# A change to a kernel

A Trainium2 kernel in raw Bass. Each change is traced through the code before it is run; then its result is given, and at the end why.

## The inputs

From the reference program:

~~~python
kernel_name = 'mk_adj_preln_d1_adj_r2_3eb7bd'
_drawn_inputs = setup_inputs
def setup_inputs(seed: int=0):
    np.random.seed(seed)
    _w = jnp.asarray
    def _rec_inputs():
        import jax
        import jax.numpy as jnp
        _gk = jax.random.key(seed)
        x = -0.0002928 + 1 * jax.random.normal(jax.random.fold_in(_gk, 1), (4096, 256), jnp.float32)
        _w = (1.0 + jnp.arange(4096, dtype=jnp.float32)) ** (-0.5)
        _w = _w / _w.mean()
        _pij = jnp.clip(0.000976562 * _w[:, None] * _w[None, :], 0.0, 1.0)
        _a = jax.random.uniform(jax.random.fold_in(_gk, 2), (4096, 4096)) < _pij
        adj = _a.astype(jnp.int32)
        return (x, adj)
    x, adj = _rec_inputs()
    def _L0_gnn_setup():
        import jax, jax.numpy as jnp
        import numpy as np
        N, D_IN, D_OUT = (4096, 256, 256)
        key = jax.random.key(seed)
        ks = jax.random.split(key, 8)
        scale_in = 1.0 / np.sqrt(D_IN)
        scale_cat = 1.0 / np.sqrt(2 * D_OUT)
        return {'x': jax.random.normal(ks[0], (N, D_IN), dtype=jnp.float32), 'adj': jax.random.randint(ks[1], (N, N), 0, 2, dtype=jnp.int32), 'W_self': jax.random.uniform(ks[2], (D_IN, D_OUT), jnp.float32, -scale_in, scale_in), 'b_self': jax.random.uniform(ks[3], (D_OUT,), jnp.float32, -scale_in, scale_in), 'W_nb': jax.random.uniform(ks[4], (D_IN, D_OUT), jnp.float32, -scale_in, scale_in), 'b_nb': jax.random.uniform(ks[5], (D_OUT,), jnp.float32, -scale_in, scale_in), 'W_comb': jax.random.uniform(ks[6], (2 * D_OUT, D_OUT), jnp.float32, -scale_cat, scale_cat), 'b_comb': jax.random.uniform(ks[7], (D_OUT,), jnp.float32, -scale_cat, scale_cat)}
    _L0_gnn_all = _L0_gnn_setup()
    _L0_gnn_in = {k: v for k, v in _L0_gnn_all.items() if k in ('W_self', 'b_self', 'W_nb', 'b_nb', 'W_comb', 'b_comb')}
    del _L0_gnn_all
    return {'x': x, 'adj': adj, 'L0_gnn_W_self': _L0_gnn_in['W_self'], 'L0_gnn_b_self': _L0_gnn_in['b_self'], 'L0_gnn_W_nb': _L0_gnn_in['W_nb'], 'L0_gnn_b_nb': _L0_gnn_in['b_nb'], 'L0_gnn_W_comb': _L0_gnn_in['W_comb'], 'L0_gnn_b_comb': _L0_gnn_in['b_comb']}
def setup_inputs(seed=0):
    import zlib
    import numpy as np
    out = dict(_drawn_inputs(seed))
    spreads = {}
    factors = {'L0_gnn_b_self': 5.977, 'L0_gnn_b_nb': 5.284, 'L0_gnn_b_comb': 3.14}
    for name, (base, spread) in spreads.items():
        noise = np.random.default_rng([zlib.crc32(name.encode()), seed]).standard_normal(out[name].shape)
        drawn = base * np.exp(spread * noise) if base else spread * noise
        out[name] = jnp.asarray(drawn.astype(out[name].dtype))
    for name, factor in factors.items():
        out[name] = (out[name] * factor).astype(out[name].dtype)
    return out
~~~

## The kernel

This version passes the check below.

~~~python
from contextlib import ExitStack
import concourse.bass as bass
from concourse import mybir
ALU = mybir.AluOpType
ACT = mybir.ActivationFunctionType
F32 = mybir.dt.float32
F16 = mybir.dt.float16
I32 = mybir.dt.int32
P = 128
EPS = 1e-5
LIMIT = 1024.0
MAGNITUDE = 0x7FFFFFFF
EXPONENT = 0x7F800000
INVERSE = 254 << 23
TINY = 1e-30
GROUP = 4
BODY = 8
MASKS = 4
RAWS = 2 * MASKS
Z_BANKS = 4
WARM_UP = 10
def gnn_kernel(nc, x, adj_t, w_self_t, w_nb_t, w_comb, b_hidden, b_comb, out):
    N, D = x.shape
    T = N // P
    KC = D // P
    HALF = T * P // 2
    DW = D + 1
    PITCH = D + 8
    x_dram = x.rearrange("(p t) d -> p t d", p=P)
    out_dram = out.rearrange("(p t) d -> p t d", p=P)
    with ExitStack() as ctx:
        def sb(name, shape, dt):
            return ctx.enter_context(nc.sbuf_tensor(name, shape, dt))
        def psum(name, shape, dt):
            return ctx.enter_context(nc.psum_tensor(name, shape, dt))
        def sem(name):
            return ctx.enter_context(nc.semaphore(name))
        x_sb = sb("x_sb", [P, T, D], F32)
        s_sb = sb("s_sb", [P, T, D], F32)
        z_hi = sb("z_hi", [P, T, PITCH], F16)
        z_lo = sb("z_lo", [P, T, D], F16)
        raw = sb("raw", [P, RAWS, HALF], I32)
        mask = sb("mask", [P, MASKS, 2 * HALF], F16)
        mask_halves = mask[:, :, :].rearrange("p s (e n) -> p (s e) n", e=2)
        w_fold = sb("w_fold", [P, KC, 2 * D], F32)
        unscale = sb("unscale", [P, D], F32)
        bias = sb("bias", [P, D], F32)
        ident = sb("ident", [P, P], F32)
        ones = sb("ones", [P, P], F32)
        h = sb("h", [P, 2, D], F32)
        h_t = sb("h_t", [P, 2, KC, P], F32)
        moments = sb("moments", [P, GROUP, 6], F32)
        mean_sum = sb("mean_sum", [P, GROUP], F32)
        mean_gap = sb("mean_gap", [P, GROUP], F32)
        square_sum = sb("square_sum", [P, GROUP], F32)
        within = sb("within", [P, GROUP], F32)
        between = sb("between", [P, GROUP], F32)
        var_eps = sb("var_eps", [P, GROUP], F32)
        std = sb("std", [P, GROUP], F32)
        r0 = sb("r0", [P, GROUP], F32)
        newton_a = sb("newton_a", [P, GROUP], F32)
        newton_b = sb("newton_b", [P, GROUP], F32)
        rstd = sb("rstd", [P, 2, GROUP], F32)
        shift = sb("shift", [P, 2, GROUP], F32)
        deg = sb("deg", [P, 1], F32)
        rdeg = sb("rdeg", [P, 1], F32)
        mean_nb = sb("mean_nb", [P, D], F32)
        pre = sb("pre", [P, D], F32)
        b_cols = sb("b_cols", [P, 2 * KC], F32)
        w_stage = mask[:, MASKS - 1, :].bitcast(F32)
        ws_t = w_stage[:, 0:KC * D].rearrange("p (c n) -> p c n", c=KC)
        wn_t = w_stage[:, KC * D:2 * KC * D].rearrange("p (c n) -> p c n", c=KC)
        wc = w_stage[:, 2 * KC * D:4 * KC * D].rearrange("p (c n) -> p c n", c=2 * KC)
        stage2 = mask[:, MASKS - 2, :].bitcast(F32)
        abs_wn = stage2[:, 0:KC * D].rearrange("p (c n) -> p c n", c=KC)
        b_wide = stage2[:, KC * D:KC * D + 2 * KC * P].rearrange("p (c n) -> p c n", c=2 * KC)
        b_comb_bc = stage2[:, 5 * D:6 * D]
        share = stage2[:, 6 * D:7 * D]
        rescale = stage2[:, 7 * D:8 * D]
        acc = [psum(f"acc{i}", [P, 512], F32) for i in range(2)]
        ps_ht = [psum(f"ps_ht{i}", [P, 512], F32) for i in range(2)]
        ps_zs = [psum(f"ps_zs{i}", [P, 512], F32) for i in range(Z_BANKS)]
        ps_wn, ps_ws = ps_zs[0:KC], ps_zs[KC:2 * KC]
        ps_colsum, ps_bias = acc
        x_landed = [sem(f"x_landed{i}") for i in range(2)]
        wn_landed = sem("wn_landed")
        ws_landed = sem("ws_landed")
        biases_landed = sem("biases_landed")
        early_landed = [sem(f"early_landed{i}") for i in range(2)]
        raw_landed = [sem(f"raw_landed{i}") for i in range(RAWS)]
        ident_zero = sem("ident_zero")
        ident_ready = sem("ident_ready")
        degree_ones_ready = sem("degree_ones_ready")
        ones_ready = sem("ones_ready")
        b_wide_ready = sem("b_wide_ready")
        wn_folded = sem("wn_folded")
        ws_folded = sem("ws_folded")
        ws_ready = sem("ws_ready")
        abs_ready = sem("abs_ready")
        colsum_ready = sem("colsum_ready")
        share_ready = sem("share_ready")
        unscale_ready = sem("unscale_ready")
        rescale_ready = sem("rescale_ready")
        bias_summed = sem("bias_summed")
        bias_ready = sem("bias_ready")
        wn_ready = sem("wn_ready")
        moments_ready = sem("moments_ready")
        sums_ready = sem("sums_ready")
        parts_ready = sem("parts_ready")
        var_ready = sem("var_ready")
        std_ready = sem("std_ready")
        r0_ready = sem("r0_ready")
        newton_a_ready = sem("newton_a_ready")
        newton_b_ready = sem("newton_b_ready")
        rstd_ready = sem("rstd_ready")
        shift_ready = sem("shift_ready")
        h_ready = sem("h_ready")
        ht_in_psum = sem("ht_in_psum")
        ht_ready = sem("ht_ready")
        zs_in_psum = sem("zs_in_psum")
        zs_copied = sem("zs_copied")
        zs_taken = sem("zs_taken")
        bias_added = sem("bias_added")
        converted = sem("converted")
        tile_summed = sem("tile_summed")
        deg_ready = sem("deg_ready")
        rdeg_ready = sem("rdeg_ready")
        acc_taken = sem("acc_taken")
        pre_ready = sem("pre_ready")
        out_ready = sem("out_ready")
        stored = sem("stored")
        def row(tensor, t):
            if isinstance(t, int):
                return tensor[:, t, :]
            return tensor[:, bass.ds(t, 1), :].rearrange("p a n -> p (a n)")
        block = ctx.enter_context(nc.Block())
        @block.sync
        def _(sp):
            def load_x(group):
                tiles = slice(group * GROUP, (group + 1) * GROUP)
                sp.dma_start(x_sb[:, tiles, :], x_dram[:, tiles, :]).then_inc(x_landed[group % 2], 16)
            wc_dram = w_comb.rearrange("(c p) n -> p c n", p=P)
            sp.dma_start(wn_t, w_nb_t.rearrange("(c p) n -> p c n", p=P)).then_inc(wn_landed, 16)
            sp.dma_start(wc[:, KC:2 * KC, :], wc_dram[:, KC:2 * KC, :]).then_inc(wn_landed, 16)
            load_x(0)
            sp.dma_start(b_cols[:, :], b_hidden).then_inc(biases_landed, 16)
            sp.dma_start(b_comb_bc, b_comb.broadcast_to([P, D])).then_inc(biases_landed, 16)
            sp.dma_start(ws_t, w_self_t.rearrange("(c p) n -> p c n", p=P)).then_inc(ws_landed, 16)
            sp.dma_start(wc[:, 0:KC, :], wc_dram[:, 0:KC, :]).then_inc(ws_landed, 16)
            load_x(1)
            for group in range(2, T // GROUP):
                sp.wait_ge(x_landed[group % 2], 16 * (group // 2))
                load_x(group)
            for half in range(RAWS):
                if half >= 2:
                    sp.wait_ge(early_landed[half % 2], 16 * (half // 2))
                sp.dma_start(raw[:, half, :], adj_t[half]).then_inc(early_landed[half % 2], 16)
            with sp.Fori(1, T // MASKS) as turn:
                for slot in range(RAWS):
                    sp.wait_ge(converted, turn * RAWS + (slot + 1 - RAWS))
                    sp.dma_start(raw[:, slot, :],
                                 adj_t[bass.ds(turn * RAWS + slot, 1)].rearrange("a p n -> p (a n)")
                                 ).then_inc(raw_landed[slot], 16)
        @block.gpsimd
        def _(pool):
            nc.gpsimd.memset(ident[:], 0.0).then_inc(ident_zero, 1)
            pool.wait_ge(ident_zero, 1)
            nc.gpsimd.affine_select(out=ident[:], in_=ident[:], compare_op=ALU.not_equal, fill=1.0, base=0,
                                    pattern=[[-1, P]], channel_multiplier=1).then_inc(ident_ready, 1)
            nc.gpsimd.memset(z_hi[:, :, D:DW], 1.0).then_inc(degree_ones_ready, 1)
            pool.wait_ge(ones_ready, 1)
            pool.wait_ge(biases_landed, 2 * 16)
            for c in range(2 * KC):
                last = nc.gpsimd.tensor_scalar(b_wide[:, c, :], ones[:], b_cols[:, c:c + 1], None, ALU.mult)
            last.then_inc(b_wide_ready, 1)
            pool.wait_ge(bias_ready, 1)
            def add_bias(t):
                pool.wait_ge(zs_copied, t + 1)
                nc.gpsimd.tensor_tensor(row(s_sb, t), row(s_sb, t), bias[:], ALU.add).then_inc(bias_added, 1)
            with pool.Fori(0, T) as t:
                add_bias(t)
        @block.scalar
        def _(act):
            def normalise(t, k):
                pair, q = k // GROUP, k % GROUP
                nc.scalar.activation(h[:, k % 2, :], row(x_sb, t), ACT.Relu, bias=shift[:, pair, q:q + 1],
                                     scale=rstd[:, pair, q:q + 1]).then_inc(h_ready, 1)
            def take_ht(t, b):
                act.wait_ge(ht_in_psum, t + 1)
                nc.scalar.copy(h_t[:, b].rearrange("p c n -> p (c n)"), ps_ht[b][:, 0:D]).then_inc(ht_ready, 1)
            def copy_zs(t, b):
                act.wait_ge(zs_in_psum, t + 1)
                nc.scalar.copy(row(z_hi, t)[:, 0:D], ps_zs[b][:, 0:D])
                nc.scalar.copy(row(s_sb, t), ps_zs[b][:, D:2 * D]).then_inc(zs_copied, 1)
            def project(turn):
                peeled = isinstance(turn, int)
                for k in range(BODY):
                    t = turn * BODY + k
                    if k % GROUP == 0:
                        group = turn * (BODY // GROUP) + k // GROUP
                        act.wait_ge(var_ready, group + 1)
                        nc.scalar.activation(std[:], var_eps[:], ACT.Sqrt).then_inc(std_ready, 1)
                        act.wait_ge(shift_ready, group + 1)
                    if not peeled or k >= 2:
                        act.wait_ge(ht_in_psum, t - 1)
                    normalise(t, k)
                    if not peeled or k >= 3:
                        act.wait_ge(zs_in_psum, t - 2)
                    if not peeled or k >= 1:
                        take_ht(t - 1, (k - 1) % 2)
                    if peeled and k == 0:
                        act.wait_ge(ws_folded, 1)
                        for c in range(KC):
                            last = nc.scalar.copy(w_fold[:, c, D:2 * D], ps_ws[c][:, 0:D])
                        last.then_inc(ws_ready, 1)
                    if not peeled or k >= 2:
                        copy_zs(t - 2, (k - 2) % Z_BANKS)
            project(0)
            with act.Fori(1, T // BODY) as turn:
                project(turn)
            act.wait_ge(zs_in_psum, T - 2)
            take_ht(T - 1, 1)
            copy_zs(T - 2, (T - 2) % Z_BANKS)
            copy_zs(T - 1, (T - 1) % Z_BANKS)
            with act.Fori(0, T // MASKS - 1) as turn:
                act.wait_ge(out_ready, (turn + 1) * MASKS)
                act.dma_start(out_dram[:, bass.ds(turn * MASKS, MASKS), :],
                              x_sb[:, bass.ds(turn * MASKS, MASKS), :]).then_inc(stored, 16)
            for t in range(T - MASKS, T):
                act.wait_ge(out_ready, t + 1)
                act.dma_start(out_dram[:, t, :], x_sb[:, t, :]).then_inc(stored, 16)
            act.wait_ge(stored, 16 * (T // MASKS - 1 + MASKS))
        @block.vector
        def _(dve):
            def variance(group):
                for q in range(GROUP):
                    last = nc.vector.bn_stats(moments[:, q, :], row(x_sb, group * GROUP + q))
                last.then_inc(moments_ready, 1)
                dve.wait_ge(moments_ready, group + 1)
                nc.vector.tensor_tensor(mean_sum[:], moments[:, :, 1], moments[:, :, 4], ALU.add)
                nc.vector.tensor_tensor(mean_gap[:], moments[:, :, 1], moments[:, :, 4], ALU.subtract)
                nc.vector.tensor_tensor(square_sum[:], moments[:, :, 2], moments[:, :, 5],
                                        ALU.add).then_inc(sums_ready, 1)
                dve.wait_ge(sums_ready, group + 1)
                nc.vector.tensor_scalar(within[:], square_sum[:], 1.0 / D, EPS, ALU.mult, ALU.add)
                nc.vector.scalar_tensor_tensor(out=between[:], in0=mean_gap[:], scalar=0.25, in1=mean_gap[:],
                                               op0=ALU.mult, op1=ALU.mult).then_inc(parts_ready, 1)
                dve.wait_ge(parts_ready, group + 1)
                nc.vector.tensor_tensor(var_eps[:], within[:], between[:], ALU.add).then_inc(var_ready, 1)
            def normaliser(group, pair, peeled):
                dve.wait_ge(std_ready, group + 1)
                nc.vector.reciprocal(r0[:], std[:]).then_inc(r0_ready, 1)
                dve.wait_ge(r0_ready, group + 1)
                nc.vector.tensor_tensor(newton_a[:], var_eps[:], r0[:], ALU.mult).then_inc(newton_a_ready, 1)
                dve.wait_ge(newton_a_ready, group + 1)
                nc.vector.scalar_tensor_tensor(out=newton_b[:], in0=newton_a[:], scalar=-0.5, in1=r0[:],
                                               op0=ALU.mult, op1=ALU.mult).then_inc(newton_b_ready, 1)
                dve.wait_ge(newton_b_ready, group + 1)
                if not peeled:
                    dve.wait_ge(h_ready, (group - 1) * GROUP)
                nc.vector.scalar_tensor_tensor(out=rstd[:, pair, :], in0=newton_b[:], scalar=1.5, in1=r0[:],
                                               op0=ALU.add, op1=ALU.mult).then_inc(rstd_ready, 1)
                dve.wait_ge(rstd_ready, group + 1)
                nc.vector.scalar_tensor_tensor(out=shift[:, pair, :], in0=mean_sum[:], scalar=-0.5,
                                               in1=rstd[:, pair, :], op0=ALU.mult,
                                               op1=ALU.mult).then_inc(shift_ready, 1)
            def low_part(group):
                for q in range(GROUP):
                    t, b = group * GROUP + q, q % Z_BANKS
                    dve.wait_ge(zs_copied, t + 1)
                    nc.vector.tensor_tensor(row(z_lo, t), ps_zs[b][:, 0:D], row(z_hi, t)[:, 0:D],
                                            ALU.subtract).then_inc(zs_taken, 1)
            def to_mask(half):
                nc.vector.tensor_scalar(row(mask_halves, half), row(raw, half), 0, None,
                                        ALU.is_gt).then_inc(converted, 1)
            nc.vector.memset(ones[:], 1.0).then_inc(ones_ready, 1)
            dve.wait_ge(x_landed[0], 16)
            variance(0)
            dve.wait_ge(wn_folded, 1)
            for c in range(KC):
                last = nc.vector.tensor_scalar(abs_wn[:, c, :].bitcast(I32), ps_wn[c][:, 0:D].bitcast(I32),
                                               MAGNITUDE, None, ALU.bitwise_and)
            last.then_inc(abs_ready, 1)
            normaliser(0, 0, True)
            dve.wait_ge(colsum_ready, 1)
            nc.vector.tensor_scalar(share, ps_colsum[:, 0:D], TINY, 1.0 / LIMIT,
                                    ALU.max, ALU.mult).then_inc(share_ready, 1)
            dve.wait_ge(share_ready, 1)
            nc.vector.tensor_scalar(unscale[:].bitcast(I32), share.bitcast(I32), EXPONENT, None,
                                    ALU.bitwise_and).then_inc(unscale_ready, 1)
            dve.wait_ge(unscale_ready, 1)
            nc.vector.tensor_scalar(rescale.bitcast(I32), unscale[:].bitcast(I32), -1.0, float(INVERSE),
                                    ALU.mult, ALU.add).then_inc(rescale_ready, 1)
            dve.wait_ge(rescale_ready, 1)
            for c in range(KC):
                last = nc.vector.tensor_tensor(w_fold[:, c, 0:D], ps_wn[c][:, 0:D], rescale, ALU.mult)
            last.then_inc(wn_ready, 1)
            dve.wait_ge(bias_summed, 1)
            nc.vector.tensor_tensor(bias[:], ps_bias[:, 0:D], b_comb_bc, ALU.add).then_inc(bias_ready, 1)
            dve.wait_ge(x_landed[1], 16)
            variance(1)
            normaliser(1, 1, True)
            low_part(0)
            dve.wait_ge(early_landed[0], 16)
            to_mask(0)
            with dve.Fori(1, T // BODY) as turn:
                dve.wait_ge(x_landed[0], turn * 16 + 16)
                variance(turn * 2)
                normaliser(turn * 2, 0, False)
                dve.wait_ge(early_landed[1], turn * 16)
                to_mask(turn * 2 - 1)
                low_part(turn * 2 - 1)
                dve.wait_ge(x_landed[1], turn * 16 + 16)
                variance(turn * 2 + 1)
                normaliser(turn * 2 + 1, 1, False)
                dve.wait_ge(early_landed[0], turn * 16 + 16)
                to_mask(turn * 2)
                low_part(turn * 2)
            low_part(T // GROUP - 1)
            dve.wait_ge(early_landed[1], 16 * RAWS // 2)
            to_mask(RAWS - 1)
            dve.wait_ge(bias_added, T)
            def finish(t, b):
                dve.wait_ge(tile_summed, t + 1)
                nc.vector.tensor_scalar(deg[:], acc[b][:, D:DW], 1.0, None, ALU.max).then_inc(deg_ready, 1)
                dve.wait_ge(deg_ready, t + 1)
                nc.vector.reciprocal(rdeg[:], deg[:]).then_inc(rdeg_ready, 1)
                dve.wait_ge(rdeg_ready, t + 1)
                nc.vector.scalar_tensor_tensor(out=mean_nb[:], in0=acc[b][:, 0:D], scalar=rdeg[:], in1=unscale[:],
                                               op0=ALU.mult, op1=ALU.mult).then_inc(acc_taken, 1)
                dve.wait_ge(acc_taken, t + 1)
                nc.vector.tensor_tensor(pre[:], mean_nb[:], row(s_sb, t), ALU.add).then_inc(pre_ready, 1)
                dve.wait_ge(pre_ready, t + 1)
                nc.vector.scalar_tensor_tensor(out=row(x_sb, t), in0=pre[:], scalar=0.0, in1=row(x_sb, t),
                                               op0=ALU.max, op1=ALU.add).then_inc(out_ready, 1)
            with dve.Fori(0, T // MASKS - 1) as turn:
                for k in range(MASKS):
                    finish(turn * MASKS + k, k % 2)
                    for slot in (2 * k, 2 * k + 1):
                        dve.wait_ge(raw_landed[slot], turn * 16 + 16)
                        to_mask(slot)
            for k in range(MASKS):
                finish(T - MASKS + k, k % 2)
        @block.tensor
        def _(pe):
            pe.wait_ge(ones_ready, 1)
            for _ in range(WARM_UP):
                nc.tensor.matmul(ps_bias[:, 0:P], ones[:], ones[:], start=True, stop=True)
            def fold(w_t, offset, target, c):
                for m in range(KC):
                    last = nc.tensor.matmul(target[c][:, 0:D], w_t[:, m, c * P:(c + 1) * P], wc[:, offset + m, :],
                                            start=(m == 0), stop=(m == KC - 1))
                return last
            pe.wait_ge(wn_landed, 2 * 16)
            for c in range(KC):
                last = fold(wn_t, KC, ps_wn, c)
            last.then_inc(wn_folded, 1)
            pe.wait_ge(ws_landed, 2 * 16)
            fold(ws_t, 0, ps_ws, 0)
            pe.wait_ge(abs_ready, 1)
            for c in range(KC):
                last = nc.tensor.matmul(ps_colsum[:, 0:D], ones[:], abs_wn[:, c, :],
                                        start=(c == 0), stop=(c == KC - 1))
            last.then_inc(colsum_ready, 1)
            fold(ws_t, 0, ps_ws, 1).then_inc(ws_folded, 1)
            pe.wait_ge(b_wide_ready, 1)
            for c in range(2 * KC):
                last = nc.tensor.matmul(ps_bias[:, 0:D], b_wide[:, c, :], wc[:, c, :],
                                        start=(c == 0), stop=(c == 2 * KC - 1))
            last.then_inc(bias_summed, 1)
            pe.wait_ge(ident_ready, 1)
            def transpose_h(t, b):
                pe.wait_ge(h_ready, t + 1)
                for c in range(KC):
                    last = nc.tensor.transpose(ps_ht[b][:, c * P:(c + 1) * P], h[:, b, c * P:(c + 1) * P], ident[:])
                last.then_inc(ht_in_psum, 1)
            def products(t, b, bank):
                pe.wait_ge(ht_ready, t + 1)
                for c in range(KC):
                    last = nc.tensor.matmul(ps_zs[bank][:, :], h_t[:, b, c, :], w_fold[:, c, :],
                                            start=(c == 0), stop=(c == KC - 1))
                last.then_inc(zs_in_psum, 1)
            def project(turn):
                peeled = isinstance(turn, int)
                for k in range(BODY):
                    t = turn * BODY + k
                    if not peeled or k >= 2:
                        pe.wait_ge(ht_ready, t - 1)
                    transpose_h(t, k % 2)
                    if peeled and k == 1:
                        pe.wait_ge(wn_ready, 1)
                        pe.wait_ge(ws_ready, 1)
                    if not peeled or k > Z_BANKS:
                        pe.wait_ge(zs_taken, t - Z_BANKS)
                    if not peeled or k >= 1:
                        products(t - 1, (k - 1) % 2, (k - 1) % Z_BANKS)
            project(0)
            with pe.Fori(1, T // BODY) as turn:
                project(turn)
            pe.wait_ge(zs_taken, T - Z_BANKS)
            products(T - 1, 1, (T - 1) % Z_BANKS)
            pe.wait_ge(degree_ones_ready, 1)
            def sum_tile(t, k):
                peeled = isinstance(t, int)
                b = k % 2
                if not peeled or k >= 2:
                    pe.wait_ge(acc_taken, t - 1)
                for j in range(T):
                    if j % (T // 2) == 0:
                        pe.wait_ge(converted, t * 2 + (1 + j // (T // 2)))
                    if peeled and k == 0 and j >= T - GROUP:
                        pe.wait_ge(zs_taken, j + 1)
                    m = mask[:, k, j * P:(j + 1) * P]
                    if j < T - 1:
                        nc.tensor.matmul(acc[b][:, 0:DW], m, z_hi[:, j, 0:DW], start=(j == 0), stop=False)
                        nc.tensor.matmul(acc[b][:, 0:D], m, z_lo[:, j, :], start=False, stop=False)
                    else:
                        nc.tensor.matmul(acc[b][:, 0:D], m, z_lo[:, j, :], start=False, stop=False)
                        nc.tensor.matmul(acc[b][:, 0:DW], m, z_hi[:, j, 0:DW], start=False,
                                         stop=True).then_inc(tile_summed, 1)
            for k in range(MASKS):
                sum_tile(k, k)
            with pe.Fori(1, T // MASKS) as turn:
                for k in range(MASKS):
                    sum_tile(turn * MASKS + k, k)
def kernel(x, adj, L0_gnn_W_self, L0_gnn_b_self, L0_gnn_W_nb, L0_gnn_b_nb, L0_gnn_W_comb, L0_gnn_b_comb):
    import numpy as np
    import concourse.bacc as bacc
    from concourse.bass_utils import run_bass_kernel_spmd
    x, adj = np.asarray(x), np.asarray(adj)
    N, D = x.shape
    T, KC = N // P, D // P
    adj_t = adj.reshape(P, T, P, 2, T // 2).transpose(1, 3, 2, 4, 0).reshape(2 * T, P, N // 2)
    columns = [np.asarray(b).reshape(KC, P).T for b in (L0_gnn_b_self, L0_gnn_b_nb)]
    arrays = {
        "x": x,
        "adj_t": adj_t,
        "w_self_t": np.asarray(L0_gnn_W_self).T,
        "w_nb_t": np.asarray(L0_gnn_W_nb).T,
        "w_comb": np.asarray(L0_gnn_W_comb),
        "b_hidden": np.concatenate(columns, axis=1),
        "b_comb": np.asarray(L0_gnn_b_comb).reshape(1, D),
    }
    arrays = {name: np.ascontiguousarray(a) for name, a in arrays.items()}
    nc = bacc.Bacc("TRN2", target_bir_lowering=False, num_devices=1)
    ins = [nc.dram_tensor(name, a.shape, mybir.dt.from_np(a.dtype), kind="ExternalInput").ap()
           for name, a in arrays.items()]
    out = nc.dram_tensor("out", (N, D), F32, kind="ExternalOutput").ap()
    gnn_kernel(nc, *ins, out)
    return run_bass_kernel_spmd(nc, [arrays], core_ids=[0]).results[0]["out"]
~~~

## The check

Each version is built for the chip and then run in the instruction-level simulator with its race detector on. The run must end, and the outputs must be finite and agree with the reference within bounds. A version can fail by a data race, a semaphore race, a deadlock, NaN or inf, wrong values, a read of memory that it has not written, or a refusal by the build. The simulator fills memory that was never written with NaN and refuses most reads of bytes that still belong to an earlier tile. The race detector takes semaphore waits and drains, with what follows from them, as order. Queue order serves between TensorE's matmuls and transposes, except in the row-tile case below; on another engine it does not order a compute instruction's write after an earlier compute instruction's read, whatever the distance. It also counts as data races, when nothing orders them, two engines on one PSUM bank and 32-partition quadrant, reads included; two matmuls from different row tiles of one tiling mode into one bank and quadrant; and two Pool instructions in which different Q7 cores both read or both write the same 16 partitions, the cores being counted from each operand's start partition. A wait on an engine's compute instruction covers its earlier compute instructions. Most reads of SBUF or PSUM bytes last written under another tensor's name are refused, padding included.

## Change 1, to the kernel above

~~~diff
--- before.py
+++ after.py
@@ -15,6 +15,7 @@
 TINY = 1e-30
 GROUP = 4
 BODY = 8
+LEVELS = 5
 MASKS = 4
 RAWS = 2 * MASKS
 Z_BANKS = 4
@@ -24,8 +25,6 @@
     T = N // P
     KC = D // P
     HALF = T * P // 2
-    DW = D + 1
-    PITCH = D + 8
     x_dram = x.rearrange("(p t) d -> p t d", p=P)
     out_dram = out.rearrange("(p t) d -> p t d", p=P)
     with ExitStack() as ctx:
@@ -37,8 +36,7 @@
             return ctx.enter_context(nc.semaphore(name))
         x_sb = sb("x_sb", [P, T, D], F32)
         s_sb = sb("s_sb", [P, T, D], F32)
-        z_hi = sb("z_hi", [P, T, PITCH], F16)
-        z_lo = sb("z_lo", [P, T, D], F16)
+        z = sb("z", [P, T, 2 * D], F16)
         raw = sb("raw", [P, RAWS, HALF], I32)
         mask = sb("mask", [P, MASKS, 2 * HALF], F16)
         mask_halves = mask[:, :, :].rearrange("p s (e n) -> p (s e) n", e=2)
@@ -47,8 +45,12 @@
         bias = sb("bias", [P, D], F32)
         ident = sb("ident", [P, P], F32)
         ones = sb("ones", [P, P], F32)
-        h = sb("h", [P, 2, D], F32)
-        h_t = sb("h_t", [P, 2, KC, P], F32)
+        ones_column = sb("ones_column", [P, 1], F16)
+        h_space = sb("h_space", [P, 4, D], F32)
+        h = h_space[:, 0:2, :]
+        h_t = h_space[:, 2:4, :].rearrange("p b (c n) -> p b c n", c=KC)
+        block_sums = h_space[:, :, :].rearrange("p b n -> p (b n)").bitcast(F16)
+        counts = sb("counts", [P, 2, P], F16)
         moments = sb("moments", [P, GROUP, 6], F32)
         mean_sum = sb("mean_sum", [P, GROUP], F32)
         mean_gap = sb("mean_gap", [P, GROUP], F32)
@@ -64,7 +66,8 @@
         shift = sb("shift", [P, 2, GROUP], F32)
         deg = sb("deg", [P, 1], F32)
         rdeg = sb("rdeg", [P, 1], F32)
-        mean_nb = sb("mean_nb", [P, D], F32)
+        low_sum = sb("low_sum", [P, D], F32)
+        whole_sum = sb("whole_sum", [P, D], F32)
         pre = sb("pre", [P, D], F32)
         b_cols = sb("b_cols", [P, 2 * KC], F32)
         w_stage = mask[:, MASKS - 1, :].bitcast(F32)
@@ -82,6 +85,7 @@
         ps_zs = [psum(f"ps_zs{i}", [P, 512], F32) for i in range(Z_BANKS)]
         ps_wn, ps_ws = ps_zs[0:KC], ps_zs[KC:2 * KC]
         ps_colsum, ps_bias = acc
+        ps_deg = ps_ht
         x_landed = [sem(f"x_landed{i}") for i in range(2)]
         wn_landed = sem("wn_landed")
         ws_landed = sem("ws_landed")
@@ -90,7 +94,6 @@
         raw_landed = [sem(f"raw_landed{i}") for i in range(RAWS)]
         ident_zero = sem("ident_zero")
         ident_ready = sem("ident_ready")
-        degree_ones_ready = sem("degree_ones_ready")
         ones_ready = sem("ones_ready")
         b_wide_ready = sem("b_wide_ready")
         wn_folded = sem("wn_folded")
@@ -123,10 +126,14 @@
         bias_added = sem("bias_added")
         converted = sem("converted")
         tile_summed = sem("tile_summed")
+        counts_step = [sem(f"counts_step{i}") for i in range(LEVELS)]
         deg_ready = sem("deg_ready")
         rdeg_ready = sem("rdeg_ready")
-        acc_taken = sem("acc_taken")
+        low_sum_ready = sem("low_sum_ready")
+        whole_sum_ready = sem("whole_sum_ready")
+        scaled_ready = sem("scaled_ready")
         pre_ready = sem("pre_ready")
+        relu_ready = sem("relu_ready")
         out_ready = sem("out_ready")
         stored = sem("stored")
         def row(tensor, t):
@@ -167,7 +174,6 @@
             pool.wait_ge(ident_zero, 1)
             nc.gpsimd.affine_select(out=ident[:], in_=ident[:], compare_op=ALU.not_equal, fill=1.0, base=0,
                                     pattern=[[-1, P]], channel_multiplier=1).then_inc(ident_ready, 1)
-            nc.gpsimd.memset(z_hi[:, :, D:DW], 1.0).then_inc(degree_ones_ready, 1)
             pool.wait_ge(ones_ready, 1)
             pool.wait_ge(biases_landed, 2 * 16)
             for c in range(2 * KC):
@@ -179,6 +185,11 @@
                 nc.gpsimd.tensor_tensor(row(s_sb, t), row(s_sb, t), bias[:], ALU.add).then_inc(bias_added, 1)
             with pool.Fori(0, T) as t:
                 add_bias(t)
+            with pool.Fori(0, T) as t:
+                pool.wait_ge(scaled_ready, t + 1)
+                nc.gpsimd.tensor_tensor(pre[:], pre[:], row(s_sb, t), ALU.add).then_inc(pre_ready, 1)
+                pool.wait_ge(relu_ready, t + 1)
+                nc.gpsimd.tensor_tensor(row(x_sb, t), row(x_sb, t), pre[:], ALU.add).then_inc(out_ready, 1)
         @block.scalar
         def _(act):
             def normalise(t, k):
@@ -190,43 +201,61 @@
                 nc.scalar.copy(h_t[:, b].rearrange("p c n -> p (c n)"), ps_ht[b][:, 0:D]).then_inc(ht_ready, 1)
             def copy_zs(t, b):
                 act.wait_ge(zs_in_psum, t + 1)
-                nc.scalar.copy(row(z_hi, t)[:, 0:D], ps_zs[b][:, 0:D])
+                nc.scalar.copy(row(z, t)[:, 0:D], ps_zs[b][:, 0:D])
                 nc.scalar.copy(row(s_sb, t), ps_zs[b][:, D:2 * D]).then_inc(zs_copied, 1)
-            def project(turn):
-                peeled = isinstance(turn, int)
-                for k in range(BODY):
-                    t = turn * BODY + k
-                    if k % GROUP == 0:
-                        group = turn * (BODY // GROUP) + k // GROUP
-                        act.wait_ge(var_ready, group + 1)
-                        nc.scalar.activation(std[:], var_eps[:], ACT.Sqrt).then_inc(std_ready, 1)
-                        act.wait_ge(shift_ready, group + 1)
-                    if not peeled or k >= 2:
-                        act.wait_ge(ht_in_psum, t - 1)
-                    normalise(t, k)
-                    if not peeled or k >= 3:
-                        act.wait_ge(zs_in_psum, t - 2)
-                    if not peeled or k >= 1:
-                        take_ht(t - 1, (k - 1) % 2)
-                    if peeled and k == 0:
-                        act.wait_ge(ws_folded, 1)
-                        for c in range(KC):
-                            last = nc.scalar.copy(w_fold[:, c, D:2 * D], ps_ws[c][:, 0:D])
-                        last.then_inc(ws_ready, 1)
-                    if not peeled or k >= 2:
-                        copy_zs(t - 2, (k - 2) % Z_BANKS)
-            project(0)
+            def deviation(group):
+                act.wait_ge(var_ready, group + 1)
+                nc.scalar.activation(std[:], var_eps[:], ACT.Sqrt).then_inc(std_ready, 1)
+            def step(t, k):
+                first = T if not isinstance(t, int) else t
+                if k % GROUP == 0:
+                    act.wait_ge(shift_ready, t + GROUP)
+                if first >= 2:
+                    act.wait_ge(ht_in_psum, t - 1)
+                normalise(t, k)
+                if first >= 3:
+                    act.wait_ge(zs_in_psum, t - 2)
+                if first >= 1:
+                    take_ht(t - 1, (k - 1) % 2)
+                if first >= 2:
+                    copy_zs(t - 2, (k - 2) % Z_BANKS)
+            deviation(0)
+            step(0, 0)
+            act.wait_ge(ws_folded, 1)
+            for c in range(KC):
+                last = nc.scalar.copy(w_fold[:, c, D:2 * D], ps_ws[c][:, 0:D])
+            last.then_inc(ws_ready, 1)
+            step(1, 1)
+            step(2, 2)
+            deviation(1)
+            for t in range(3, BODY - 1):
+                step(t, t)
             with act.Fori(1, T // BODY) as turn:
-                project(turn)
+                deviation(turn * 2)
+                step(turn * BODY - 1, BODY - 1)
+                for k in range(0, 3):
+                    step(turn * BODY + k, k)
+                deviation(turn * 2 + 1)
+                for k in range(3, BODY - 1):
+                    step(turn * BODY + k, k)
+            step(T - 1, BODY - 1)
             act.wait_ge(zs_in_psum, T - 2)
             take_ht(T - 1, 1)
             copy_zs(T - 2, (T - 2) % Z_BANKS)
             copy_zs(T - 1, (T - 1) % Z_BANKS)
+            def finish(t, b):
+                act.wait_ge(tile_summed, t + 1)
+                nc.scalar.copy(low_sum[:], acc[b][:, D:2 * D]).then_inc(low_sum_ready, 1)
+                act.wait_ge(pre_ready, t + 1)
+                nc.scalar.activation(pre[:], pre[:], ACT.Relu).then_inc(relu_ready, 1)
             with act.Fori(0, T // MASKS - 1) as turn:
+                for k in range(MASKS):
+                    finish(turn * MASKS + k, k % 2)
                 act.wait_ge(out_ready, (turn + 1) * MASKS)
                 act.dma_start(out_dram[:, bass.ds(turn * MASKS, MASKS), :],
                               x_sb[:, bass.ds(turn * MASKS, MASKS), :]).then_inc(stored, 16)
             for t in range(T - MASKS, T):
+                finish(t, t % 2)
                 act.wait_ge(out_ready, t + 1)
                 act.dma_start(out_dram[:, t, :], x_sb[:, t, :]).then_inc(stored, 16)
             act.wait_ge(stored, 16 * (T // MASKS - 1 + MASKS))
@@ -263,16 +292,15 @@
                 dve.wait_ge(rstd_ready, group + 1)
                 nc.vector.scalar_tensor_tensor(out=shift[:, pair, :], in0=mean_sum[:], scalar=-0.5,
                                                in1=rstd[:, pair, :], op0=ALU.mult,
-                                               op1=ALU.mult).then_inc(shift_ready, 1)
-            def low_part(group):
-                for q in range(GROUP):
-                    t, b = group * GROUP + q, q % Z_BANKS
-                    dve.wait_ge(zs_copied, t + 1)
-                    nc.vector.tensor_tensor(row(z_lo, t), ps_zs[b][:, 0:D], row(z_hi, t)[:, 0:D],
-                                            ALU.subtract).then_inc(zs_taken, 1)
+                                               op1=ALU.mult).then_inc(shift_ready, GROUP)
+            def low_part(t, b):
+                dve.wait_ge(zs_copied, t + 1)
+                nc.vector.tensor_tensor(row(z, t)[:, D:2 * D], ps_zs[b][:, 0:D], row(z, t)[:, 0:D],
+                                        ALU.subtract).then_inc(zs_taken, 1)
             def to_mask(half):
                 nc.vector.tensor_scalar(row(mask_halves, half), row(raw, half), 0, None,
                                         ALU.is_gt).then_inc(converted, 1)
+            nc.vector.memset(ones_column[:], 1.0)
             nc.vector.memset(ones[:], 1.0).then_inc(ones_ready, 1)
             dve.wait_ge(x_landed[0], 16)
             variance(0)
@@ -300,7 +328,8 @@
             dve.wait_ge(x_landed[1], 16)
             variance(1)
             normaliser(1, 1, True)
-            low_part(0)
+            for t in range(0, GROUP - 1):
+                low_part(t, t % Z_BANKS)
             dve.wait_ge(early_landed[0], 16)
             to_mask(0)
             with dve.Fori(1, T // BODY) as turn:
@@ -309,38 +338,57 @@
                 normaliser(turn * 2, 0, False)
                 dve.wait_ge(early_landed[1], turn * 16)
                 to_mask(turn * 2 - 1)
-                low_part(turn * 2 - 1)
+                for t in range(-GROUP - 1, -1):
+                    low_part(turn * BODY + t, t % Z_BANKS)
                 dve.wait_ge(x_landed[1], turn * 16 + 16)
                 variance(turn * 2 + 1)
                 normaliser(turn * 2 + 1, 1, False)
                 dve.wait_ge(early_landed[0], turn * 16 + 16)
                 to_mask(turn * 2)
-                low_part(turn * 2)
-            low_part(T // GROUP - 1)
+                for t in range(-1, GROUP - 1):
+                    low_part(turn * BODY + t, t % Z_BANKS)
+            for t in range(T - GROUP - 1, T):
+                low_part(t, t % Z_BANKS)
             dve.wait_ge(early_landed[1], 16 * RAWS // 2)
             to_mask(RAWS - 1)
-            dve.wait_ge(bias_added, T)
+            def count(t, k):
+                for level in range(LEVELS):
+                    width = HALF >> level
+                    if level == 0:
+                        left, right = mask[:, k, 0:HALF], mask[:, k, HALF:2 * HALF]
+                    else:
+                        dve.wait_ge(counts_step[level - 1], t + 1)
+                        left, right = block_sums[:, 0:width], block_sums[:, width:2 * width]
+                    target = block_sums[:, 0:width] if level < LEVELS - 1 else counts[:, k % 2, :]
+                    nc.vector.tensor_tensor(target, left, right, ALU.add).then_inc(counts_step[level], 1)
             def finish(t, b):
                 dve.wait_ge(tile_summed, t + 1)
-                nc.vector.tensor_scalar(deg[:], acc[b][:, D:DW], 1.0, None, ALU.max).then_inc(deg_ready, 1)
+                nc.vector.tensor_scalar(deg[:], ps_deg[b][:, 0:1], 1.0, None, ALU.max).then_inc(deg_ready, 1)
+                dve.wait_ge(low_sum_ready, t + 1)
+                nc.vector.tensor_tensor(whole_sum[:], acc[b][:, 0:D], low_sum[:], ALU.add).then_inc(whole_sum_ready, 1)
                 dve.wait_ge(deg_ready, t + 1)
                 nc.vector.reciprocal(rdeg[:], deg[:]).then_inc(rdeg_ready, 1)
                 dve.wait_ge(rdeg_ready, t + 1)
-                nc.vector.scalar_tensor_tensor(out=mean_nb[:], in0=acc[b][:, 0:D], scalar=rdeg[:], in1=unscale[:],
-                                               op0=ALU.mult, op1=ALU.mult).then_inc(acc_taken, 1)
-                dve.wait_ge(acc_taken, t + 1)
-                nc.vector.tensor_tensor(pre[:], mean_nb[:], row(s_sb, t), ALU.add).then_inc(pre_ready, 1)
-                dve.wait_ge(pre_ready, t + 1)
-                nc.vector.scalar_tensor_tensor(out=row(x_sb, t), in0=pre[:], scalar=0.0, in1=row(x_sb, t),
-                                               op0=ALU.max, op1=ALU.add).then_inc(out_ready, 1)
-            with dve.Fori(0, T // MASKS - 1) as turn:
+                dve.wait_ge(whole_sum_ready, t + 1)
+                if not isinstance(t, int) or t > 0:
+                    dve.wait_ge(out_ready, t)
+                nc.vector.scalar_tensor_tensor(out=pre[:], in0=whole_sum[:], scalar=rdeg[:], in1=unscale[:],
+                                               op0=ALU.mult, op1=ALU.mult).then_inc(scaled_ready, 1)
+            def replace(turn, k):
+                for slot in (2 * k, 2 * k + 1):
+                    dve.wait_ge(raw_landed[slot], turn * 16 + 16)
+                    to_mask(slot)
+            def main_turn(turn, last):
                 for k in range(MASKS):
-                    finish(turn * MASKS + k, k % 2)
-                    for slot in (2 * k, 2 * k + 1):
-                        dve.wait_ge(raw_landed[slot], turn * 16 + 16)
-                        to_mask(slot)
-            for k in range(MASKS):
-                finish(T - MASKS + k, k % 2)
+                    t = turn * MASKS + k
+                    count(t, k)
+                    finish(t, k % 2)
+                    if not last:
+                        replace(turn, k)
+            main_turn(0, False)
+            with dve.Fori(1, T // MASKS - 1) as turn:
+                main_turn(turn, False)
+            main_turn(T // MASKS - 1, True)
         @block.tensor
         def _(pe):
             pe.wait_ge(ones_ready, 1)
@@ -399,25 +447,21 @@
                 project(turn)
             pe.wait_ge(zs_taken, T - Z_BANKS)
             products(T - 1, 1, (T - 1) % Z_BANKS)
-            pe.wait_ge(degree_ones_ready, 1)
             def sum_tile(t, k):
                 peeled = isinstance(t, int)
                 b = k % 2
                 if not peeled or k >= 2:
-                    pe.wait_ge(acc_taken, t - 1)
+                    pe.wait_ge(scaled_ready, t - 1)
                 for j in range(T):
                     if j % (T // 2) == 0:
                         pe.wait_ge(converted, t * 2 + (1 + j // (T // 2)))
-                    if peeled and k == 0 and j >= T - GROUP:
+                    if peeled and k == 0 and j >= T - GROUP - 1:
                         pe.wait_ge(zs_taken, j + 1)
-                    m = mask[:, k, j * P:(j + 1) * P]
-                    if j < T - 1:
-                        nc.tensor.matmul(acc[b][:, 0:DW], m, z_hi[:, j, 0:DW], start=(j == 0), stop=False)
-                        nc.tensor.matmul(acc[b][:, 0:D], m, z_lo[:, j, :], start=False, stop=False)
-                    else:
-                        nc.tensor.matmul(acc[b][:, 0:D], m, z_lo[:, j, :], start=False, stop=False)
-                        nc.tensor.matmul(acc[b][:, 0:DW], m, z_hi[:, j, 0:DW], start=False,
-                                         stop=True).then_inc(tile_summed, 1)
+                    last = nc.tensor.matmul(acc[b][:, :], mask[:, k, j * P:(j + 1) * P], z[:, j, :],
+                                            start=(j == 0), stop=(j == T - 1))
+                pe.wait_ge(counts_step[LEVELS - 1], t + 1)
+                nc.tensor.matmul(ps_deg[b][:, 0:1], counts[:, b, :], ones_column[:],
+                                 start=True, stop=True).then_inc(tile_summed, 1)
             for k in range(MASKS):
                 sum_tile(k, k)
             with pe.Fori(1, T // MASKS) as turn:
~~~

### Trace

1. The hunks in order, with N=4096, D=256, T=32, KC=2, HALF=2048.
- Constants: `LEVELS = 5` is added; `DW` and `PITCH` go.
- `z` [P,32,512] F16 replaces `z_hi` and `z_lo`.
- `h` and `h_t` become views of `h_space`, which `block_sums` also covers; `ones_column` and `counts` are new.
- `mean_nb` becomes `low_sum` plus `whole_sum`; `ps_deg = ps_ht`.
- Semaphores: `degree_ones_ready` and `acc_taken` go; `counts_step[0..4]`, `low_sum_ready`, `whole_sum_ready`, `scaled_ready` and `relu_ready` arrive.
- Pool loses one memset and gains a loop over `pre` and `x_sb`.
- ACT: `deviation` and `step` replace `project`; `finish` is added.
- DVE: `shift_ready` steps by 4, `low_part` is per tile, `bias_added` is no longer awaited, and `count`, `finish` and `main_turn` are rewritten.
- PE: one 512-wide matmul per j, then a degree matmul.

2. Space per partition in bytes. x_sb, s_sb, z and mask take 4×32768=131072; raw takes 65536, giving 196608. Adding w_fold 4096, unscale and bias 2048, ident and ones 1024, h_space 4096 and counts 512 gives 208384. Then low_sum, whole_sum and pre add 3072, moments 96, ten [P,4] tensors 160, rstd and shift 64, deg and rdeg 8, b_cols 16, ones_column 2: 211802. The Trainium skill's SBUF page gives about 208 KiB usable, which is 212992. About 1,200 bytes remain, and even padding the small tensors to 64 bytes would add only about 800. It fits, narrowly. PSUM stays at 8 banks.

3. ACT order against DVE order: does the moved `deviation` make a cycle? Start: `deviation(0)` gives std_ready 1, DVE gives shift_ready 4, and `step(0,0)` waits for 0+4. `step(2,2)` ends with `copy_zs(0)`, needing products(0) and hence `wn_ready` and `ws_ready`; both come before `variance(1)`. `deviation(1)` then meets var_ready 2. DVE's low_part(0..2) needs zs_copied 3, from step(4), which needs shift_ready 8, already given.

4. Middle, turn=1. `deviation(2)` needs var_ready 3, and DVE reaches variance(2) after low_part(2). `step(7,7)` uses pair 1, q 3. `normaliser(2,0)` waits for h_ready 4. DVE low_part runs t=3..6; low_part(6) needs copy_zs(6) in step(8), which needs shift_ready 12 (given) and products(6), which PE issues after zs_taken 3 (given). step(10) needs products(8) behind zs_taken 5, inside 3..6. After `deviation(3)`, low_part 7..10 needs step(12), with shift_ready 16 given. No cycle. Banks: (-5)%4=3 for tile 3, (7-2)%4=1 for tile 5, (0-2)%4=2 for tile 6. All agree.

5. End: the last turn leaves zs_taken at 27. PE t=31 waits for 27. ACT step(29) makes zs_copied 28, low_part(27) makes zs_taken 28, and `products(T - 1, ...)` proceeds. `sum_tile(0,0)` reads z rows 0..27 under zs_taken 28, and rows 27..31 under `if peeled and k == 0 and j >= T - GROUP - 1`. Closed.

6. Is `then_inc(shift_ready, GROUP)` legal? The skill's overview says compute semaphores increment by 1; the code here increments by 4 on a DVE instruction. DVE is the sole incrementer, so values run 4, 8, ... 32 and `t + GROUP` meets exactly one of them. Whether the builder refuses a step of 4 is not settled by the printed lines; it stays a small risk.

7. `block_sums` over `h_space`: who still uses h when count(0,0) writes all 4096 bytes? DVE has waited for zs_copied 32 in low_part(31). That ACT copy follows zs_in_psum 32, so all PE transposes and products are complete, and ACT's own earlier writes are covered. The bytes keep one tensor name.

8. Count arithmetic: widths are 2048, 1024, 512, 256, 128; the last writes `counts[:, k % 2, :]`. Each fold keeps the column modulo 128, so block sums of at most 32 are exact in F16, and `counts.T @ ones_column` is the degree. In-place halves use identical starts, and each level waits for the previous one. Level 0 of the next tile follows `tile_summed`, which PE gives only after counts_step[4].

9. count reads masks that DVE itself wrote, with no wait on `converted`. Halves 0 to 5 were issued before the moments_ready wait of variance(7), which covers them. Halves 6 and 7 are read first by count(3,3), after the waits of count(0). A replaced slot is read four tiles later, behind many waits. Overwriting slot k follows tile_summed t+1 and the counts_step waits.

10. PSUM. `ps_deg[b]` reuses the ps_ht banks: PE has waited for ht_ready 32, so ACT's last reads are over. acc[b] is read by ACT (`low_sum`), then by DVE after `low_sum_ready`, so the two never share the bank together. PE returns to bank b after `scaled_ready` t-1, which follows both reads and the deg read through deg_ready and rdeg_ready. ps_colsum and ps_bias readers precede the DVE low parts PE has waited on.

11. Tail buffers. `rdeg` for t+1 must follow the scaled read at t: DVE waits for low_sum_ready t+2, ACT issued that copy after pre_ready t+1, and Pool after scaled_ready t+1. `low_sum` is rewritten behind the same pre_ready chain. `pre` is rewritten after `dve.wait_ge(out_ready, t)`. Pool's x_sb write follows ACT and DVE readers through relu_ready. Each DMA out waits for out_ready.

12. `dve.wait_ge(bias_added, T)` is gone, and nobody waits for `bias_added`. Is s_sb settled for Pool's read? For t≥1, Pool waited for relu_ready, which rests on pre_ready, covering every add_bias. For t=0 only queue order lies between `add_bias(0)` and the read of row 0, with 31 adds between. The GPSIMD page warns that successive Pool instructions are no barrier between cores; here every operand starts at partition 0, so each core reads only what it wrote itself. The check's stated whatever-the-distance clause is for a write after a read, and this is a read after a write far back. It is the one pair without a semaphore.

13. Operands: Pool touches only SBUF; DVE takes one PSUM input; the matmuls pair F16 with F16, and N=512 fills one bank. Removing the ones column loses nothing, since ones_column is written before `ones_ready`. z columns 0:256 and 256:512 sum separately and are rejoined in whole_sum, so values stay as before.

14. Forecast: the schedule has no cycle, and rewrites of reused bytes are ordered. The riskiest new access is block_sums over h_space, closed by `dve.wait_ge(zs_copied, t + 1)` at t=31. Residual doubts, in order: a race report on s_sb row 0 in Pool (step 12), then a refusal of the step of 4 (step 6) or of space. A pass is the likelier result.

Verdict before the run: it passes the check (chance of passing: 70 in 100).

### Result

The version failed with a data race.

~~~text
RaceCondition: Single-core race (core 0)
READ(s_sb) without proper synchronization with prior op WRITE(s_sb) which is Pool instruction #12, but this READ is only synchronized with Pool instructions through #11.
Prior Instruction I-193 :  PL TensorTensor out=[dt.float32@s_sb_set:R[Pool_tmp_198][[8192, 128], [1, 256]]] in=[dt.float32@s_sb_set:R[Pool_tmp_198][[8192, 128], [1, 256]], dt.float32@bias_set:[[256, 128], [1, 256]]] op=AluOpType.add  update:S[bias_added]++1
Current Instruction I-210 :  PL TensorTensor out=[dt.float32@pre_set:[[256, 128], [1, 256]]] in=[dt.float32@pre_set:[[256, 128], [1, 256]], dt.float32@s_sb_set:R[Pool_tmp_215][[8192, 128], [1, 256]]] op=AluOpType.add  update:S[pre_ready]++1
~~~

## Trying a fix

Step 12 found this pair. The WRITE(s_sb), I-193, is the `add_bias` instruction that updates `bias_added`; the READ, I-210, updates `pre_ready` in the new Pool loop. A repair has to order them on Pool: a wait for `bias_added` at `T` between the loops covers every row.

~~~diff
--- before.py
+++ after.py
@@ -186,4 +186,5 @@
             with pool.Fori(0, T) as t:
                 add_bias(t)
+            pool.wait_ge(bias_added, T)
             with pool.Fori(0, T) as t:
                 pool.wait_ge(scaled_ready, t + 1)
~~~

The first loop gives exactly 32 increments of `bias_added`, so the wait is met once those adds complete, and it precedes every new read of `s_sb`. Nothing in those adds depends on the second loop, so no cycle arises, and no space is added. The remaining risk is a second race in the tail or in the fold over `block_sums` that this report hid; the recounted waits there hold. Chance of passing: 88 in 100.

The patched version passed the check.

The run confirms that the added wait removes the reported race and that no other fault stood behind it in this check; the patched version was not run on a chip. The patch cures the fault. It gives up only the freedom of the first trip to overlap adds of later rows, since later trips rest on `relu_ready`. `dve.wait_ge(bias_added, T)` before `main_turn(0, False)` would, by the code, order the reads through `scaled_ready`.

## Why change 1 failed

The deciding rule is in the check's text: semaphore waits and drains are order, and queue order serves between TensorE's matmuls and transposes, except in the row-tile case. In the passing kernel DVE read `s_sb` behind `dve.wait_ge(bias_added, T)`; the change moved the read to Pool and dropped that wait.

Harm on a chip is unclear: both operands start at partition 0, so each Q7 core reads what it wrote, and the GPSIMD page's stale-read warning concerns different cores. With 31 adds between, harm looks unlikely.

The trace in hindsight. Step 12 reached the exact pair and let it go. It wrote "this is a read after a write far back" and took the clause on a write after an earlier read as the only limit on queue order, assuming without checking that distance would serve a Pool read after a write. The removed `dve.wait_ge(bias_added, T)`, together with a semaphore incremented and never awaited, showed the gap before the run.

The step's partition reasoning bears on a hazard between different cores, but does not answer the missing completion wait. Step 14 then ranked this race first among the doubts and still forecast a pass.

Step 6's doubt over `then_inc(shift_ready, GROUP)` and step 2's over space did not come about: the version built and ran to the race, and the patched version keeps both and passed. The byte sum of 211802 recounts correctly. Step 13's "values stay as before" holds only up to rounding: the high and low products used to accumulate in one fp32 sum, and they are now summed apart and added once in `whole_sum`.

To carry over. When a read moves to the engine that wrote the data and the old reader's wait is deleted, check that a semaphore wait or a drain, direct or by way of other engines, orders the write before the first trip's read; on Pool, neither queue position nor distance stood in for it in this check.
